# Loading the second half of the layer-1 weights later, and re-timing the load queue of a two-layer LoRA kernel

A Trainium2 kernel in raw Bass, reviewed for correctness before it was run.

## The reference

~~~python
import numpy as np
import jax
import jax.numpy as jnp
def _softmax(x, axis=-1):
    return jax.nn.softmax(x, axis=axis)
def _gelu(x):
    return jax.nn.gelu(x, approximate=True)
def _silu(x):
    return jax.nn.silu(x)
def _sigmoid(x):
    return jax.nn.sigmoid(x)
def _layernorm(x, axis=-1, eps=1e-05):
    m = jnp.mean(x, axis=axis, keepdims=True)
    v = jnp.var(x, axis=axis, keepdims=True)
    return (x - m) / jnp.sqrt(v + eps)
def _scatter_add(tgt, idx, src, axis=0):
    return tgt.at[idx].add(src)
def _segment_sum(src, seg, n):
    return jax.ops.segment_sum(src, seg, n)
kernel_name = 'mk_cond_resid_d2_seqx_r4_ffe75e'
def setup_inputs(seed: int=0):
    np.random.seed(seed)
    _w = jnp.asarray
    def _rec_inputs():
        import jax
        import jax.numpy as jnp
        _rk = jax.random.key(seed)
        x = -0.000125 + 0.9999 * jax.random.normal(jax.random.fold_in(_rk, 1), (8, 256, 1024), jnp.float32)
        _lenS = 256 - jax.random.randint(jax.random.fold_in(_rk, 7), (8,), 0, max(1, 256 // 4) + 1, jnp.int32)
        _lenS2 = 256 - jax.random.randint(jax.random.fold_in(_rk, 8), (8,), 0, max(1, 256 // 4) + 1, jnp.int32)
        itok_B_0_2 = jax.random.randint(jax.random.fold_in(_rk, 11), (8,), 0, 3, jnp.int32)
        itok_B_0_23 = jax.random.randint(jax.random.fold_in(_rk, 12), (8,), 0, 24, jnp.int32)
        return (x, itok_B_0_2, itok_B_0_23)
    x, itok_B_0_2, itok_B_0_23 = _rec_inputs()
    def _L0_cond_setup():
        import jax, jax.numpy as jnp
        import numpy as np
        B, S, D_IN, D_OUT = (4, 512, 1024, 1024)
        R, NUM_LABELERS = (32, 5)
        LORA_SCALING = 16 / 32
        key = jax.random.key(seed)
        k1, k2, k3, k4, k5 = jax.random.split(key, 5)
        x = jax.random.normal(k1, (B, S, D_IN), dtype=jnp.float32)
        labeler_index = jax.random.randint(k2, (B,), 0, NUM_LABELERS, dtype=jnp.int64)
        W = jax.random.normal(k3, (D_OUT, D_IN), dtype=jnp.float32) * 0.02
        lora_A = jax.random.normal(k4, (NUM_LABELERS, D_IN, R), dtype=jnp.float32) * 0.02
        lora_B_w = jax.random.normal(k5, (D_OUT, R), dtype=jnp.float32) * 0.02
        return {'x': x, 'labeler_index': labeler_index, 'W': W, 'lora_A': lora_A, 'lora_B_w': lora_B_w}
    _L0_cond_all = _L0_cond_setup()
    _L0_cond_in = {k: v for k, v in _L0_cond_all.items() if k in ('W', 'lora_A', 'lora_B_w')}
    del _L0_cond_all
    def _L1_cond_setup():
        import jax, jax.numpy as jnp
        import numpy as np
        R = 16
        ALPHA = 32
        SCALING = ALPHA / R
        SLOTS = 32
        IN_F = 1024
        OUT_F = 1024
        B, T = (8, 256)
        key = jax.random.key(seed)
        k1, k2, k3, k4, k5, k6 = jax.random.split(key, 6)
        x = jax.random.normal(k1, (B, T, IN_F), dtype=jnp.float32)
        adapter_mapping = jax.random.randint(k2, (B,), 0, SLOTS, dtype=jnp.int32)
        W = jax.random.normal(k3, (OUT_F, IN_F), dtype=jnp.float32) * 0.02
        b = jax.random.normal(k4, (OUT_F,), dtype=jnp.float32) * 0.02
        lora_As = jax.random.normal(k5, (SLOTS, IN_F, R), dtype=jnp.float32) * 0.02
        lora_Bs = jax.random.normal(k6, (SLOTS, R, OUT_F), dtype=jnp.float32) * 0.02
        return {'x': x, 'adapter_mapping': adapter_mapping, 'W': W, 'b': b, 'lora_As': lora_As, 'lora_Bs': lora_Bs}
    _L1_cond_all = _L1_cond_setup()
    _L1_cond_in = {k: v for k, v in _L1_cond_all.items() if k in ('W', 'b', 'lora_As', 'lora_Bs')}
    del _L1_cond_all
    return {'x': x, 'itok_B_0_2': itok_B_0_2, 'itok_B_0_23': itok_B_0_23, 'L0_cond_W': _L0_cond_in['W'], 'L0_cond_lora_A': _L0_cond_in['lora_A'], 'L0_cond_lora_B_w': _L0_cond_in['lora_B_w'], 'L1_cond_W': _L1_cond_in['W'], 'L1_cond_b': _L1_cond_in['b'], 'L1_cond_lora_As': _L1_cond_in['lora_As'], 'L1_cond_lora_Bs': _L1_cond_in['lora_Bs']}
def reference(x, itok_B_0_2, itok_B_0_23, L0_cond_W, L0_cond_lora_A, L0_cond_lora_B_w, L1_cond_W, L1_cond_b, L1_cond_lora_As, L1_cond_lora_Bs):
    import jax
    import jax.numpy as jnp
    def _L0_cond_ref(x, labeler_index, W, lora_A, lora_B_w):
        import jax, jax.numpy as jnp
        import numpy as np
        B, S, D_IN, D_OUT = (4, 512, 1024, 1024)
        R, NUM_LABELERS = (32, 5)
        LORA_SCALING = 16 / 32
        base = jnp.einsum('bsi,oi->bso', x, W)
        labelers_A = lora_A[labeler_index]
        low = jnp.einsum('bsi,bir->bsr', x, labelers_A)
        delta = jnp.einsum('bsr,or->bso', low, lora_B_w) * LORA_SCALING
        return base + delta
    def _L1_cond_ref(x, adapter_mapping, W, b, lora_As, lora_Bs):
        import jax, jax.numpy as jnp
        import numpy as np
        R = 16
        ALPHA = 32
        SCALING = ALPHA / R
        SLOTS = 32
        IN_F = 1024
        OUT_F = 1024
        B, T = (8, 256)
        base_out = jnp.einsum('bti,oi->bto', x, W) + b
        A = lora_As[adapter_mapping]
        Bm = lora_Bs[adapter_mapping]
        lora_h = jnp.einsum('bti,bir->btr', x, A)
        lora_out = jnp.einsum('btr,bro->bto', lora_h, Bm)
        return base_out + lora_out * SCALING
    x = x + _L0_cond_ref(x, itok_B_0_2, L0_cond_W, L0_cond_lora_A, L0_cond_lora_B_w)
    x = x + _L1_cond_ref(x, itok_B_0_23, L1_cond_W, L1_cond_b, L1_cond_lora_As, L1_cond_lora_Bs)
    return x
_drawn_inputs = setup_inputs
def setup_inputs(seed=0):
    import zlib
    import numpy as np
    out = dict(_drawn_inputs(seed))
    spreads = {}
    factors = {'L1_cond_b': 5.047}
    for name, (base, spread) in spreads.items():
        noise = np.random.default_rng([zlib.crc32(name.encode()), seed]).standard_normal(out[name].shape)
        drawn = base * np.exp(spread * noise) if base else spread * noise
        out[name] = jnp.asarray(drawn.astype(out[name].dtype))
    for name, factor in factors.items():
        out[name] = (out[name] * factor).astype(out[name].dtype)
    return out
~~~

## The kernel before

This version passed the check below.

~~~python
from contextlib import ExitStack
import concourse.bass as bass
from concourse import mybir
ACT = mybir.ActivationFunctionType
ALU = mybir.AluOpType
F32 = mybir.dt.float32
F32R = mybir.dt.float32r
NC = 4
T = 512
NK = 8
NO = 8
R = 32
NB = 7
NR = 4
NZ = 2
WARM = 9
SCALE = (16.0 / 32.0, 32.0 / 16.0)
def pe_program():
    prog, pos = [], 0.0
    tile_end, la_end, start = {}, {}, {}
    def put(entry, cost):
        nonlocal pos
        prog.append(entry)
        pos += cost
    for ph in range(2 * NC):
        start[ph] = pos
        first = 4 if ph == 0 else 0
        mains = [(o, k) for k in range(NK) for o in range(first)]
        mains += [(o, k) for o in range(first, NO) for k in range(NK)]
        at_a = NK * max(first, 1) - 1
        waiting, ready = [], None
        for i, (o, k) in enumerate(mains):
            for j in range(3):
                put(("mm", ph, o, k, j), 1)
            if i == at_a:
                for n in range(NK):
                    for j in range(2):
                        put(("la", ph, n, j), 1)
                la_end[ph] = pos
                ready = i + 4
            if k == NK - 1:
                waiting.append(o)
            if ready is not None and i >= ready:
                for x in waiting:
                    put(("lb", ph, x), 1)
                    tile_end[ph * NO + x] = pos
                waiting = []
        assert not waiting
    return prog, tile_end, la_end, start
def bass_two_lora_layers(nc, x, labels, w0, a0, b0, w1, bias, a1, b1, out):
    prog, tile_end, la_end, start = pe_program()
    w_d = (w0, w1)
    items = []
    for k in range(NK):
        items += [("x", 0, k), ("w", 0, k, 0)]
    items.insert(5, ("a", 0))
    items += [("b", 0, 0), ("b", 0, 1)]
    items += [("w", 0, k, 1) for k in range(NK)]
    items += [("w", 1, k, h) for h in range(2) for k in range(NK)]
    items = [((0.78 * n - 1.8) / 0.216, it) for n, it in enumerate(items)]
    early = len(items)
    assert items[-1][0] < start[1]
    for c in range(NC):
        s0, s1 = start[2 * c], start[2 * c + 1]
        items.append((s1 - 60, ("a", 2 * c + 1)))
        items += [(s1 + 12 + 4 * h, ("b", 2 * c + 1, h)) for h in range(2)]
        if c + 1 < NC:
            items += [(s1 + 20 + 6 * k, ("x", c + 1, k)) for k in range(NK)]
            items.append((s1 + 90, ("a", 2 * c + 2)))
    items.sort(key=lambda e: e[0])
    number = {it: n for n, (_, it) in enumerate(items)}
    slot_of = [n % (NR + NZ) if n < early else n % NR for n in range(len(items))]
    last_in = [max([m for m in range(n) if slot_of[m] == slot_of[n]], default=None) for n in range(len(items))]
    ctx = ExitStack()
    with ctx:
        def sb(name, shape, dt):
            return ctx.enter_context(nc.sbuf_tensor(name, shape, dt))
        def sem(name):
            return ctx.enter_context(nc.semaphore(name))
        wh = [sb(f"wh{l}", [128, NK, 1024], F32R) for l in range(2)]
        wl = [sb(f"wl{l}", [128, NK, 1024], F32R) for l in range(2)]
        vh = [sb(f"vh{l}", [128, NK, T], F32R) for l in range(2)]
        vl = [sb(f"vl{l}", [128, NK, T], F32R) for l in range(2)]
        astk = sb("astk", [128, 2, NK, 4, R], F32R)
        bstk = [sb(f"bstk{l}", [128, 1024], F32R) for l in range(2)]
        pstk = sb("pstk", [128, T], F32R)
        slots = [sb(f"raw{i}", [128, 512], F32) for i in range(NR + NZ)]
        raw = [slots[i] for i in slot_of]
        zt = slots[NR:]
        bias_t = sb("bias_t", [128, NO], F32)
        label_t = sb("label_t", [1, 16], mybir.dt.int32)
        ps = [ctx.enter_context(nc.psum_tensor(f"ps{i}", [128, 512], F32)) for i in range(8)]
        pl = ps[7]
        s_raw = [sem(f"s_raw{i}") for i in range(NR + NZ)]
        s_con = sem("s_con")
        s_lab = sem("s_lab")
        s_hi = sem("s_hi")
        s_lo = sem("s_lo")
        s_mm = sem("s_mm")
        s_la = sem("s_la")
        s_ph = sem("s_ph")
        s_w0 = sem("s_w0")
        s_w1 = sem("s_w1")
        s_az = sem("s_az")
        s_pl = sem("s_pl")
        s_t = sem("s_t")
        s_y = sem("s_y")
        s_yh = sem("s_yh")
        s_ev = sem("s_ev")
        s_zo = [sem(f"s_zo{i}") for i in range(NZ)]
        def dmas(it):
            return {"x": 1, "w": 1, "a": 2}.get(it[0]) or (1 if it[1] % 2 == 0 else 8)
        landed, total = [], [0] * (NR + NZ)
        for n, (_, it) in enumerate(items):
            total[slot_of[n]] += 16 * dmas(it)
            landed.append(total[slot_of[n]])
        def wait_raw(eng, n):
            eng.wait_ge(s_raw[slot_of[n]], landed[n])
        def raw_a(n, l):
            r = R if l == 0 else R // 2
            return raw[n][:, 0:2 * NK * r].rearrange("p (b k r) -> p b k r", b=2, k=NK)
        def tile_of(ph, o):
            return ph * NO + o
        sp, act, dve = [], [], []
        label = {}
        def read_labels(ph):
            def emit(eng):
                if ph == 0:
                    eng.wait_ge(s_lab, 16)
                c, l = divmod(ph, 2)
                top = (4, 31)[l]
                for b in range(2):
                    i = 8 * l + 2 * c + b
                    label[ph, b] = eng.value_load(label_t[:, i:i + 1], min_val=0, max_val=top)
            return emit
        def load(n, it):
            def emit(eng):
                if last_in[n] is not None:
                    eng.wait_ge(s_lo, last_in[n] + 1)
                slot, done = raw[n], s_raw[slot_of[n]]
                if it[0] == "x":
                    eng.dma_start(slot[:, :], x[it[1], it[2]]).then_inc(done, 16)
                elif it[0] == "w":
                    eng.dma_start(slot[:, :], w_d[it[1]][it[2], it[3]]).then_inc(done, 16)
                elif it[0] == "a":
                    l = it[1] % 2
                    dst = raw_a(n, l)
                    for b in range(2):
                        src = (a0, a1)[l][bass.ds(label[it[1], b], 1)].rearrange("s p f -> (s p) f")
                        eng.dma_start(dst[:, b].rearrange("p k r -> p (k r)"), src).then_inc(done, 16)
                elif it[1] % 2 == 0:
                    eng.dma_start(slot[:, :], b0[it[2]].unsqueeze(0).to_broadcast([4, R, 512])).then_inc(done, 16)
                else:
                    for b in range(2):
                        src = b1[bass.ds(label[it[1], b], 1), it[2]].rearrange("s r f -> (s r) f")
                        for q in range(4):
                            p = q * R + b * R // 2
                            eng.dma_start(slot[p:p + R // 2, :], src).then_inc(done, 16)
            return emit
        def parts(n, it):
            if it[0] == "x":
                return raw[n][:, :], vh[0][:, it[2], :], vl[0][:, it[2], :], 1.0
            if it[0] == "w":
                o = slice(512 * it[3], 512 * (it[3] + 1))
                return raw[n][:, :], wh[it[1]][:, it[2], o], wl[it[1]][:, it[2], o], 1.0
            l = it[1] % 2
            o = slice(512 * it[2], 512 * (it[2] + 1))
            return raw[n][:, :], bstk[l][:, o], bstk[l][:, o], SCALE[l]
        def a_groups(n, l):
            if l == 0:
                return [(raw_a(n, l).rearrange("p b k r -> p (b k) r"),
                         astk[:, :, :, :, :].rearrange("p b k q r -> p (b k) q r"))]
            r = R // 2
            return [(raw_a(n, l)[:, b], astk[:, b, :, :, b * r:(b + 1) * r]) for b in range(2)]
        def high(n, it):
            def emit(eng):
                wait_raw(eng, n)
                if it[0] == "x" and it[1] > 0:
                    eng.wait_ge(s_ev, tile_of(2 * it[1] - 1, 0))
                if it[0] == "b" and it[1] > 1:
                    eng.wait_ge(s_mm, tile_of(it[1] - 1, 0))
                if it[0] != "a":
                    src, hi, _, scale = parts(n, it)
                    eng.activation(hi, src, ACT.Copy, scale=scale).then_inc(s_hi, 1)
                    return
                if it[1] > 0:
                    eng.wait_ge(s_la, it[1])
                else:
                    eng.wait_ge(s_w1, 1)
                if it[1] % 2:
                    eng.wait_ge(s_az, it[1] // 2 + 1)
                for src, dst in a_groups(n, it[1] % 2):
                    m, r = src.shape[1], src.shape[2]
                    ins = eng.activation(dst[:, :, 0:3, :], src.unsqueeze(2).to_broadcast([128, m, 3, r]), ACT.Copy)
                ins.then_inc(s_hi, 1)
            return emit
        def lows(n, it):
            def emit(eng):
                eng.wait_ge(s_hi, n + 1)
                if it[0] == "a":
                    for src, dst in a_groups(n, it[1] % 2):
                        ins = eng.tensor_tensor(dst[:, :, 3, :], src, dst[:, :, 0, :].bitcast(F32), ALU.subtract)
                    ins.then_inc(s_lo, 1)
                    return
                src, hi, lo, scale = parts(n, it)
                if it[0] != "b":
                    eng.tensor_tensor(lo, src, hi.bitcast(F32), ALU.subtract).then_inc(s_lo, 1)
                    return
                rows = slice(2 * R, 3 * R)
                eng.scalar_tensor_tensor(out=lo[rows], in0=src[rows], scalar=scale, in1=hi[rows].bitcast(F32),
                                         op0=ALU.mult, op1=ALU.subtract).then_inc(s_lo, 1)
            return emit
        for n, (p, it) in enumerate(items):
            if it[0] == "a":
                sp.append((p - 80.1, read_labels(it[1])))
            sp.append((p - 80, load(n, it)))
            act.append((p, high(n, it)))
            dve.append((p + 1.5, lows(n, it)))
        def high_p(ph):
            def emit(eng):
                eng.wait_ge(s_la, ph + 1)
                eng.activation(pstk[:, :], pl[:, :], ACT.Copy).then_inc(s_ph, 1)
            return emit
        def low_p(ph):
            def emit(eng):
                eng.wait_ge(s_ph, ph + 1)
                eng.tensor_tensor(pstk[R:2 * R, :], pl[R:2 * R, :], pstk[R:2 * R, :].bitcast(F32),
                                  ALU.subtract).then_inc(s_pl, 1)
            return emit
        for ph in range(2 * NC):
            act.append((la_end[ph] + 0.5, high_p(ph)))
            dve.append((la_end[ph] + 3.5, low_p(ph)))
        def first_add(g):
            ph, o = divmod(g, NO)
            l = ph % 2
            def emit(eng):
                eng.wait_ge(s_mm, g + 1)
                bank = ps[g % NB]
                if l == 0:
                    eng.tensor_tensor(bank[:, :], bank[:, :], vl[0][:, o, :].bitcast(F32),
                                      ALU.add).then_inc(s_t, 1)
                else:
                    if g == NO:
                        eng.wait_ge(s_con, 16)
                    eng.scalar_tensor_tensor(out=bank[:, :], in0=bank[:, :], scalar=bias_t[:, o:o + 1],
                                             in1=vl[1][:, o, :].bitcast(F32), op0=ALU.add,
                                             op1=ALU.add).then_inc(s_t, 1)
            return emit
        def blocks0(g):
            return (g // (2 * NO)) * NO + g % NO
        def second_add(g):
            ph, o = divmod(g, NO)
            n = blocks0(g)
            def emit(eng):
                eng.wait_ge(s_t, g + 1)
                bank = ps[g % NB]
                if ph % 2 == 0:
                    eng.tensor_tensor(bank[:, :], bank[:, :], vh[0][:, o, :].bitcast(F32),
                                      ALU.add).then_inc(s_y, 1)
                else:
                    if n >= NZ:
                        eng.wait_ge(s_zo[n % NZ], 16 * (n // NZ))
                    eng.tensor_tensor(zt[n % NZ][:, :], bank[:, :], vh[1][:, o, :].bitcast(F32),
                                      ALU.add).then_inc(s_ev, 1)
            return emit
        def high_y(g):
            o = g % NO
            def emit(eng):
                eng.wait_ge(s_y, blocks0(g) + 1)
                eng.activation(vh[1][:, o, :], ps[g % NB][:, :], ACT.Copy).then_inc(s_yh, 1)
            return emit
        def low_y(g):
            o = g % NO
            def emit(eng):
                eng.wait_ge(s_yh, blocks0(g) + 1)
                eng.tensor_tensor(vl[1][:, o, :], ps[g % NB][:, :], vh[1][:, o, :].bitcast(F32),
                                  ALU.subtract).then_inc(s_ev, 1)
            return emit
        def store(g):
            n = blocks0(g)
            def emit(eng):
                eng.wait_ge(s_ev, g + 1)
                eng.dma_start(out[g // (2 * NO), g % NO], zt[n % NZ][:, :]).then_inc(s_zo[n % NZ], 16)
            return emit
        free_at = 0.0
        for g in range(2 * NC * NO):
            e = max(tile_end[g], free_at)
            free_at = e + 8
            dve.append((e + 0.5, first_add(g)))
            dve.append((e + 3.5, second_add(g)))
            if (g // NO) % 2 == 0:
                act.append((e + 6.0, high_y(g)))
                dve.append((e + 8.4, low_y(g)))
            else:
                sp.append((e + 7.0, store(g)))
        for queue in (sp, act, dve):
            queue.sort(key=lambda e: e[0])
        with nc.Block() as block:
            @block.sync
            def _(eng):
                for n, (_, emit) in enumerate(sp):
                    if n == 2:
                        eng.dma_start(label_t[:, :], labels).then_inc(s_lab, 16)
                    if n == 12:
                        eng.dma_start(bias_t[:, :], bias).then_inc(s_con, 16)
                    emit(eng)
                for i in range(NZ):
                    eng.wait_ge(s_zo[i], 16 * (NC * NO // NZ))
            @block.scalar
            def _(eng):
                for _, emit in act:
                    emit(eng)
            @block.vector
            def _(eng):
                eng.memset(astk[:, 0, 0:4].rearrange("p k q r -> p (k q r)").bitcast(F32), 0.0).then_inc(s_w0, 1)
                for _, emit in dve:
                    emit(eng)
            @block.gpsimd
            def _(eng):
                for c in range(NC):
                    eng.wait_ge(s_la, 2 * c + 1)
                    for b in range(2):
                        r = R // 2
                        ins = eng.memset(astk[:, b, :, :, (1 - b) * r:(2 - b) * r].bitcast(F32), 0.0)
                    ins.then_inc(s_az, 1)
            @block.tensor
            def _(eng):
                eng.wait_ge(s_w0, 1)
                for i in range(WARM):
                    ins = eng.matmul(pl[:, :], astk[:, 0, 0].rearrange("p q r -> p (q r)"),
                                     astk[:, 0, 0:4].rearrange("p k q r -> p (k q r)"), start=True, stop=True)
                ins.then_inc(s_w1, 1)
                for entry in prog:
                    kind, ph = entry[0], entry[1]
                    c, l = divmod(ph, 2)
                    if kind == "mm":
                        _, _, o, k, j = entry
                        g = tile_of(ph, o)
                        wn = number["w", l, k, o // 4]
                        if j == 0:
                            if k == 0 and g >= NB:
                                eng.wait_ge(s_ev, g - NB + 1)
                            if c == 0:
                                eng.wait_ge(s_hi, wn + 1)
                            if l == 0:
                                eng.wait_ge(s_hi, number["x", c, k] + 1)
                            else:
                                eng.wait_ge(s_ev, tile_of(ph - 1, k) + 1)
                        elif j == 1 and l == 0:
                            eng.wait_ge(s_lo, number["x", c, k] + 1)
                        elif j == 2 and c == 0:
                            eng.wait_ge(s_lo, wn + 1)
                        w = (wl if j == 2 else wh)[l][:, k, 128 * o:128 * (o + 1)]
                        v = (vl if j == 1 else vh)[l][:, k, :]
                        eng.matmul(ps[g % NB][:, :], w, v, start=(k == 0 and j == 0), stop=False)
                    elif kind == "la":
                        _, _, k, j = entry
                        if k == 0 and j == 0:
                            eng.wait_ge(s_lo, number["a", ph] + 1)
                            if ph:
                                eng.wait_ge(s_pl, ph)
                        for b in range(2):
                            cols = slice(b * T // 2, (b + 1) * T // 2)
                            ins = eng.matmul(pl[:, cols], astk[:, b, k].rearrange("p q r -> p (q r)"),
                                             (vl if j else vh)[l][:, k, cols], start=(k == 0 and j == 0 and b == 0),
                                             stop=(k == NK - 1 and j == 1), skip_group_check=True)
                        if k == NK - 1 and j == 1:
                            ins.then_inc(s_la, 1)
                    else:
                        o = entry[2]
                        eng.wait_ge(s_pl, ph + 1)
                        if l == 1 or c == 0:
                            eng.wait_ge(s_lo, number["b", ph, o // 4] + 1)
                        eng.matmul(ps[tile_of(ph, o) % NB][:, :], bstk[l][:, 128 * o:128 * (o + 1)], pstk[:, :],
                                   start=False, stop=True).then_inc(s_mm, 1)
def kernel(x, itok_B_0_2, itok_B_0_23, L0_cond_W, L0_cond_lora_A, L0_cond_lora_B_w,
           L1_cond_W, L1_cond_b, L1_cond_lora_As, L1_cond_lora_Bs):
    import numpy as np
    import concourse.bacc as bacc
    from concourse.bass_utils import run_bass_kernel_spmd
    def weights(w):
        w = np.asarray(w).reshape(2, 512, NK, 128)
        return np.ascontiguousarray(w.transpose(2, 0, 3, 1))
    def down(a, r):
        a = np.asarray(a)
        n = a.shape[0]
        return np.ascontiguousarray(a.reshape(n, NK, 128, r).transpose(0, 2, 1, 3)).reshape(n, 128, NK * r)
    xs = np.asarray(x).reshape(NC, T, NK, 128)
    lora_b0 = np.asarray(L0_cond_lora_B_w).reshape(2, 512, 32)
    lora_b1 = np.asarray(L1_cond_lora_Bs).reshape(32, 16, 2, 512)
    arrays = {
        "x": np.ascontiguousarray(xs.transpose(0, 2, 3, 1)),
        "labels": np.concatenate([np.asarray(itok_B_0_2), np.asarray(itok_B_0_23)]).reshape(1, 16),
        "w0": weights(L0_cond_W),
        "a0": down(L0_cond_lora_A, 32),
        "b0": np.ascontiguousarray(lora_b0.transpose(0, 2, 1)),
        "w1": weights(L1_cond_W),
        "bias": np.ascontiguousarray(np.asarray(L1_cond_b).reshape(NO, 128).T),
        "a1": down(L1_cond_lora_As, 16),
        "b1": np.ascontiguousarray(lora_b1.transpose(0, 2, 1, 3)),
    }
    nc = bacc.Bacc("TRN2", target_bir_lowering=False, num_devices=1, dynamic_dma_scratch_size=1024)
    args = {n: nc.dram_tensor(f"in_{n}", a.shape, mybir.dt.from_np(a.dtype), kind="ExternalInput").ap()
            for n, a in arrays.items()}
    out = nc.dram_tensor("out_z", (NC, NO, 128, T), F32, kind="ExternalOutput").ap()
    bass_two_lora_layers(nc, **args, out=out)
    r = run_bass_kernel_spmd(nc, [{f"in_{n}": a for n, a in arrays.items()}], core_ids=[0])
    z = np.asarray(r.results[0]["out_z"])
    return np.ascontiguousarray(z.transpose(0, 3, 1, 2)).reshape(8, 256, 1024)
~~~

## The change

The change moves the eight layer-1 weight blocks for output columns 512 to 1023 out of the opening burst of loads and into the first layer-1 phase, because the matmuls use them only from output tile 4 of that phase. The next chunk's activations and adapter are moved back to make room for them. On the sync queue, each load is now placed no earlier than the point where its staging slot is expected to be free. A load that must wait for a slot then no longer sits early in the queue and holds up what comes after it.

~~~diff
--- before.py
+++ after.py
@@ -55,19 +55,20 @@
         items += [("x", 0, k), ("w", 0, k, 0)]
     items.insert(5, ("a", 0))
     items += [("b", 0, 0), ("b", 0, 1)]
     items += [("w", 0, k, 1) for k in range(NK)]
-    items += [("w", 1, k, h) for h in range(2) for k in range(NK)]
+    items += [("w", 1, k, 0) for k in range(NK)]
     items = [((0.78 * n - 1.8) / 0.216, it) for n, it in enumerate(items)]
     early = len(items)
     assert items[-1][0] < start[1]
+    items += [(start[1] + 20 + 5 * k, ("w", 1, k, 1)) for k in range(NK)]
     for c in range(NC):
         s0, s1 = start[2 * c], start[2 * c + 1]
         items.append((s1 - 60, ("a", 2 * c + 1)))
         items += [(s1 + 12 + 4 * h, ("b", 2 * c + 1, h)) for h in range(2)]
         if c + 1 < NC:
-            items += [(s1 + 20 + 6 * k, ("x", c + 1, k)) for k in range(NK)]
-            items.append((s1 + 90, ("a", 2 * c + 2)))
+            items += [(s1 + 70 + 6 * k, ("x", c + 1, k)) for k in range(NK)]
+            items.append((s1 + 130, ("a", 2 * c + 2)))
     items.sort(key=lambda e: e[0])
     number = {it: n for n, (_, it) in enumerate(items)}
     slot_of = [n % (NR + NZ) if n < early else n % NR for n in range(len(items))]
     last_in = [max([m for m in range(n) if slot_of[m] == slot_of[n]], default=None) for n in range(len(items))]
@@ -210,11 +211,13 @@
                 eng.scalar_tensor_tensor(out=lo[rows], in0=src[rows], scalar=scale, in1=hi[rows].bitcast(F32),
                                          op0=ALU.mult, op1=ALU.subtract).then_inc(s_lo, 1)
             return emit
         for n, (p, it) in enumerate(items):
+            free = -1e3 if last_in[n] is None else items[last_in[n]][0] + 2
+            asked = max(p - 80, free)
             if it[0] == "a":
-                sp.append((p - 80.1, read_labels(it[1])))
-            sp.append((p - 80, load(n, it)))
+                sp.append((asked - 0.1, read_labels(it[1])))
+            sp.append((asked, load(n, it)))
             act.append((p, high(n, it)))
             dve.append((p + 1.5, lows(n, it)))
         def high_p(ph):
             def emit(eng):
~~~

## The check

The check is the build for the chip, then a run in the instruction-level simulator with its race detector on. The run must end, and the outputs must be finite and agree with the reference within bounds. The ways it can end:

A. it passes
B. a data race: two accesses to the same memory (SBUF, PSUM or DRAM) that nothing orders, a PSUM bank conflict among them
C. a semaphore race: a wait that different increments can meet, or an increment or clear that is not ordered with a wait and can change what the wait sees
D. deadlock or hang: instructions wait on each other for ever, whether the build finds the cycle, the simulator stops, or the run times out
E. NaN or inf turns up in an output or on the way
F. wrong values: finite, but they differ from the reference by more than the check allows
G. a read of memory that was never written or still holds another tile's data, or an access out of bounds
H. the build refuses the kernel: no space, an operand or instruction that the hardware rules do not allow, or a check of the builder such as low-precision accumulation
I. the chip stops the program with an error

## The review, before the run

**Numbering.** `early` falls from 43 to 35.
- Items 0 to 34 are the same as before.
- Items 35 to 45 were w(1,k,1), a(1), b(1,0), b(1,1). They are now a(1)@156, b(1,0)@228, b(1,1)@232, then w(1,k,1)@236 to 271.
- From 46 on (x(1,0)@286, …, a(2)@346 as item 54) numbers and slots are as before.
- Every `number[...]` key that the tensor queue uses still exists. The last early position is 114.4, below a(1)@156, so sorting keeps the early items first.

**Staging slots.**
- Items 35 to 38 take slots 3, 0, 1, 2. Their previous users are 33, 30, 31, 32.
- Items 39 to 45 follow 35 to 41.
- `eng.wait_ge(s_lo, last_in[n] + 1)` orders each DMA after the Vector read, and that read waited on `s_hi`, so the Scalar read is covered too.
- `landed` is accumulated per slot in item order. `asked` of a successor is at least its predecessor's position + 2, later than the predecessor's own load, so issue order per slot matches. The multi-DMA a and b items are counted by `dmas`.

**Slots 4 and 5 as output tiles.** Their last loads are items 34 and 29. Later items use `n % NR`, so slots 0 to 3 only. `second_add(8)` writes slot 4 at 272.5, behind its own wait `s_t` ≥ 9 on `first_add(8)`, which comes after `lows(34)` at 115.9 on the same queue, and `lows(34)` waited for the Scalar read. This is the same pattern as before, with more room.

**Layer-1 weights.** The tensor queue waits on `s_hi` at j=0 and on `s_lo` at j=2 with `wn = number["w", l, k, o // 4]`, which is now 38 to 45 for tiles 4 to 7. Phase 1 begins at 216 and tile 4 near 332; the last low part is at 272.5. While tiles 0 to 3 run, Scalar and Vector write only columns 512 to 1023 and the matmuls read columns 0 to 511. There is no overlap and no read before a write.

**Deadlock, the place that deserves the least trust.** The sync queue blocks in order and its sort key changed. Treating positions as times, each wait should point backwards.
- A load at `asked` ≥ p(last_in)+2 comes after `lows(last_in)` at p+1.5.
- The new loads fall at 156, 161, 230, 234, 238, 243, 248, 253, each before its high part (236 to 271).
- x(1) loads run from 258 to 306, before 286 to 328. Their high parts need `s_ev` ≥ 8, given at 224.4 by `low_y(7)`.
- a(2) loads at 312, is converted at 346, needs `s_la` ≥ 2 (256), and is used near 456.
- In the next chunk, x(2) loads at 638 to 738 and converts at 718 to 760, after `s_ev` ≥ 24 at 656.4. a(4) loads at 744, converts at 778 and is used after 864.
- Stores sit at e+7 after `second_add` at e+3.5. Tiles two apart are at least 16 apart, so `s_zo` waits also point backwards.
- `high_p(1)` at 256.5 sits among the new highs, but the `la` matmuls need only a(1) and `s_pl` ≥ 1, both done earlier.

No cycle is left.

**Labels.** Read_labels(1) is at 112.7, its a load at 112.8, its b loads at 148 and 152. For phase 3 they are at 507.9, 508, 580 and 584. The `label` dictionary is filled before each use, and no more values are live than before. The labels DMA still goes out at queue index 2, before the first read at index 5.

**Overwrites.** vh[0] and vl[0] are rewritten behind `s_ev`, bstk[1] behind `s_mm`, and astk behind `s_la` and `s_az`. These waits did not change.

**PSUM.** Bank use and start flags are untouched.

**Numerics and space.** The same blocks reach the same places with the same splitting, and no allocation changed. The Vector tie at 272.5 between `lows(45)` and `second_add(8)` involves no shared data.

A 94%, B 1.5%, C 0.5%, D 2%, E 0.3%, F 0.7%, G 0.5%, H 0.4%, I 0.1%.

Forecast: A.

## The result

The version passed the check.

## An earlier try

An earlier version of this change deadlocked:

~~~text
DeadlockException: Deadlock detected!
simulate(): machine quiescent with 39 timeline(s) still parked — deadlock:
  core 0 I-1044: parked on SemWait { wait: SyncWait { sync_type: semaphore, id: 121, ant_name: Some("s_zo0"), wait_mode: sem_ge_imm, wait_value: Some(16), wait_reg: None }, receive_overhead_ns: 7 }
  core 0 I-1046: parked on DeviceAcquire { device: Engine { engine: DVE, component: WAIT_STAGE }, role: OTHER, parts: DeviceParts { mask: 65535, mode: 0 } }
  core 0 I-1048: parked on DeviceAcquire { device: Engine { engine: DVE, component: WAIT_STAGE }, role: OTHER, parts: DeviceParts { mask: 65535, mode: 0 } }
  core 0 I-1050: parked on DeviceAcquire { device: Engine { engine: DVE, component: WAIT_STAGE }, role: OTHER, parts: DeviceParts { mask: 65535, mode: 0 } }
  core 0 I-1052: parked on DeviceAcquire { device: Engine { engine: DVE, component: WAIT_STAGE }, role: OTHER, parts: DeviceParts { mask: 65535, mode: 0 } }
  core 0 I-1054: parked on DeviceAcquire { device: Engine { engine: DVE, component: WAIT_STAGE }, role: OTHER, parts: DeviceParts { mask: 65535, mode: 0 } }
[cut]
~~~

From that version to this one:

~~~diff
--- before.py
+++ after.py
@@ -212,9 +212,11 @@
                                          op0=ALU.mult, op1=ALU.subtract).then_inc(s_lo, 1)
             return emit
         for n, (p, it) in enumerate(items):
+            free = -1e3 if last_in[n] is None else items[last_in[n]][0] + 2
+            asked = max(p - 80, free)
             if it[0] == "a":
-                sp.append((p - 80.1, read_labels(it[1])))
-            sp.append((p - 80, load(n, it)))
+                sp.append((asked - 0.1, read_labels(it[1])))
+            sp.append((asked, load(n, it)))
             act.append((p, high(n, it)))
             dve.append((p + 1.5, lows(n, it)))
         def high_p(ph):
~~~

## Which parts matter

Each of these was run through the same check:

- the change without its part at lines 59 to 59 (from `items += [("w", 1, k, h) for h in range(2) for k in range(NK)]`) of the kernel before: passed the check
- the change without its part at lines 68 to 69 (from `items += [(s1 + 20 + 6 * k, ("x", c + 1, k)) for k in range(NK)]`) of the kernel before: passed the check

## Why

The version passes because the new sort key on the sync queue never places a blocking load ahead of a store that the load's own release depends on. The earlier try is this version without that key, and it deadlocked.

**Positions.** With `start[1]` = 216, tiles 8, 9 and 10 end at 269, 282 and 307. This gives:
- `store(8)` at 276
- `second_add(10)` at 310.5
- x(1,4), which is item 50, converted at 310, with its low part at 311.5
- a(2), which is item 54, in slot 2, last used by item 50

**The earlier try, in code order.** The key was `p - 80`.
- The sync queue had the a(2) load at 266, then `store(8)` at 276.
- The Vector queue had `second_add(10)` at 310.5, then `lows(50)` at 311.5.
- The a(2) load waits for `s_lo` ≥ 51, which only `lows(50)` completes.
- `lows(50)` stands behind `second_add(10)`, which waits for `s_zo[0]` ≥ 16.
- Only `store(8)` gives that, and it stands behind the a(2) load.

The message fits. It shows a wait on `s_zo0` with value 16 and further instructions held at the DVE wait stage. In `eng.wait_ge(s_zo[n % NZ], 16 * (n // NZ))` that pair occurs only for n = 2, which is tile 10. The sync half comes from counting, because the printed message is cut.

**Why the kernel before escaped.** There x(1,4) was converted at 260, so its low part at 261.5 came well before `second_add(10)`. Moving x back by 50 put the low part one unit behind it.

**What cures it.** `asked = max(p - 80, free)`, with `free` two units after the previous user's position, moves the a(2) load to 312, behind `store(8)`. The previous user's low part is at +1.5, so the slot wait points backwards. The same pattern returns in the next chunk: a(4) would have loaded at 698, ahead of `store(24)` at 708, and now loads at 744.

**Deferred weights.** They are items 38 to 45, with the last low part at 272.5. Tile 4 of phase 1 begins at 332. The waits on `wn + 1` for `s_hi` and `s_lo` protect the reads, since `number` is built after sorting. A fixed count kept from the old order could have let matmuls read unwritten weights (not run).

**Staging slots.** `wait_ge(s_lo, last_in[n] + 1)` orders each reload after the last read. With `early` at 35, items from 35 on use slots 0 to 3, so after item 34 slots 4 and 5 serve only as output tiles.

**Runs with a part left out.**
- Without the edit of line 59 it passed, so shortening the opening burst is not needed for correctness. If the added w(1,k,1) line stayed in, each of those blocks was loaded twice. The output does not say.
- Without lines 68 to 69 it passed, so moving x and a back is not needed under the new key.

**Not settled.** The new key alone on the kernel before, and the deferred weights under the `p - 80` key with the old x positions, were not run. No timing is shown, so any gain in speed is open.

## On a chip

The deadlock argument rests on queue order and semaphore counts in the code, so it does not depend on simulated timing. The `wait_raw` sums ask for every increment of a slot's DMAs, which agrees with the Trainium skill, "DMA: Bandwidth & Descriptors": only the full count means that the data has landed. How fast the new load order runs on a chip, and how rounding to `float32r` behaves there, is settled by nothing shown.

## The review in hindsight

The forecast was right. The step that decided it was "A load at `asked` ≥ p(last_in)+2 comes after `lows(last_in)` at p+1.5", checked with real positions such as "a(2) loads at 312". It also named the queue order as the place of least trust, and the earlier try failed exactly there.

The load waits and the `s_zo` waits were checked on separate lines. The review did not say what the new key protects against: the a(2) load at 266 ahead of `store(8)` at 276, with `lows(50)` one unit behind `second_add(10)`. Sorting the two queues under the old key would have shown that cycle by reading.

A gap remains behind "No cycle is left". The Tensor queue's bank-reuse wait `eng.wait_ge(s_ev, g - NB + 1)` was not listed. It also points backwards in the stretch that changed: tile 15 starts at 407 and needs `second_add(8)` at 272.5.

## What to carry to other kernels

When a change shifts when work is converted or loaded, re-sort every in-order queue and check each blocking wait against what now stands behind it. A load that waits for a staging slot can hold back a store, and that store may be what frees the slot's last reader. Here a shift of 50 units put one low-part subtraction a single place behind an add that needed the held-back store. Placing the request no earlier than two units after the slot's previous user, and not at the fixed lead alone, removed the cycle.
